# A change to a kernel

A Trainium2 kernel in Tile for eight cores. Each change is traced through the code before it is run; then its result is given, and at the end why.

## The inputs

From the reference program:

~~~python
kernel_name = 'mk_seq_postln_d1_jaxref_r4_a18bfd'
~~~

The reference program's inputs, by name, type and shape, before any split over the cores:

~~~text
L0_attn_x: bfloat16 [4, 1024, 256]
L0_attn_Wq_down: bfloat16 [256, 1024]
L0_attn_Wk_down: bfloat16 [256, 1024]
L0_attn_Wv_down: bfloat16 [256, 1024]
L0_attn_Wq_up_c: bfloat16 [64, 8]
L0_attn_Wq_up_e: bfloat16 [64, 8]
L0_attn_Wk_up_c: bfloat16 [64, 8]
L0_attn_Wk_up_e: bfloat16 [64, 8]
L0_attn_Wv_up: bfloat16 [64, 16]
L0_attn_Wc: bfloat16 [256, 256]
L0_ffn_router_w: bfloat16 [8, 256]
L0_ffn_router_b: bfloat16 [8]
L0_ffn_temperature: bfloat16 [1]
L0_ffn_wg: bfloat16 [8, 256, 512]
L0_ffn_wp: bfloat16 [8, 256, 512]
L0_ffn_wo: bfloat16 [8, 512, 256]
~~~

## The kernel

This version passes the check below. Parts that the changes do not touch are left out, as marked.

~~~python
import math
import ml_dtypes
import numpy as np
import concourse.bass as bass
from concourse import mybir
F32 = mybir.dt.float32
BF16 = mybir.dt.bfloat16
F32R = mybir.dt.float32r
I32 = mybir.dt.int32
AF = mybir.ActivationFunctionType
ALU = mybir.AluOpType
AX = mybir.AxisListType
D_LO = 4.0e-31
D_HI = 1.0e36
def input_shard_spec():
    return {}
def _tables():
    inv = 1.0 / 10000.0 ** (np.arange(0, 8, 2, dtype=np.float32) / np.float32(8.0))
    inv8 = np.concatenate([inv, inv]).astype(np.float32)
    t = np.arange(1024, dtype=np.float32)
    ang = t[:, None] * inv8[None, :]
    sgn = np.where(np.arange(8) % 2 == 0, -1.0, 1.0).astype(np.float32)
    cs = np.concatenate([np.cos(ang), np.sin(ang) * sgn], 1).astype(np.float32)
    ident = np.eye(128, dtype=np.float32)
# ... lines 25 to 28 left out
    par = []
# ... lines 30 to 33 left out
    par = np.stack(par, 0)
    fb = np.concatenate([np.tile(t[None, :], (128, 1)), np.arange(128)[:, None]], 1)
    return ident.astype(ml_dtypes.bfloat16), par.astype(np.float32), fb.astype(np.float32)
def _plain(tc, nc, ins, out_d, fb_d, env):
    wk, ident, identf, kcs, ones = env["wk"], env["ident"], env["identf"], env["kcs"], env["ones"]
# ... lines 39 to 42 left out
    ):
        def ps2(dtype=F32):
            return fbp.tile([128, 1024 if dtype == F32 else 2048], dtype, name="fbps", tag="fbps")
        tab = fb.tile([128, 1025], F32, name="tab")
        nc.sync.dma_start(out=tab[:], in_=fb_d[:, :])
        ST = fb.tile([128, 48], BF16, name="fST")
        pieces = [("k_up_c", 16, 8), ("k_up_e", 24, 8), ("v_up", 32, 16), ("q_up_c", 0, 8), ("q_up_e", 8, 8)]
        for n, c0, w in pieces:
            nc.sync.dma_start(out=ST[:, c0:c0 + w], in_=ins["L0_attn_W" + n][:, :].unsqueeze(0).to_broadcast([2, 64, w]))
        WU = fb.tile([128, 3, 32], F32, name="fWU")
# ... lines 53 to 57 left out
        WCf = fb.tile([128, 2, 256], F32, name="fWC")
        nc.vector.tensor_copy(WCf[:], env["WC"][:])
        RWT = fb.tile([128, 2, 8], F32, name="fRWT")
# ... lines 61 to 64 left out
        X = fb.tile([128, 8, 256], BF16, name="fX")
        XT = fb.tile([128, 2, 1024], BF16, name="fXT")
        V8 = fb.tile([128, 8, 16, 16], F32, name="fV8")
        T4 = [h_[:].bitcast(F32).rearrange("p (g n) -> p g n", g=4) for h_ in env["H"]]
        X1 = fb.tile([128, 8, 256], F32, name="fX1")
        X1T = fb.tile([128, 2, 1024], BF16, name="fX1T")
        S8 = fb.tile([128, 8, 8], F32, name="fS8")
        GM = fb.tile([128, 8, 8], F32, name="fGM")
        MB = fb.tile([128, 1024], F32, name="fMB")
        row = fb.tile([128, 1], F32, name="frow")
        with tc.For_i(0, 4, 1) as b:
# ... lines 76 to 81 left out
            QK = fb.tile([128, 2, 8, 16, 16], F32, name="fQK", tag="fA")
            QKV = [QK[:, 0], QK[:, 1], V8[:]]
            for t, nm in enumerate("qkv"):
                wd = fb.tile([128, 2, 1024], BF16, name="fWD", tag="fWD")
                nc.sync.dma_start(out=wd[:], in_=ins["L0_attn_W%s_down" % nm].rearrange("(k p) n -> p k n", p=128))
                for m in range(8):
# ... lines 88 to 92 left out
                    lat = fb.tile([128, 1024], F32, name="flat", tag="big", bufs=2)
# ... lines 94 to 99 left out
            for t in range(2):
                for n in range(8):
                    pad = fb.tile([128, 16, 32], F32, name="fpad", tag="fpad", bufs=2)
# ... lines 103 to 106 left out
                    t2 = fb.tile([128, 16, 8], F32, name="ft2", tag="ft2", bufs=2)
# ... lines 108 to 119 left out
            with tc.For_i(0, 8, 1) as i:
                QI = fb.tile([128, 4, 128], F32, name="fQI", tag="fQI")
# ... lines 122 to 124 left out
                Y = fb.tile([128, 256], F32, name="fY", tag="fY")
                for h in range(16):
# ... lines 127 to 131 left out
                    sb = fb.tile([128, 1024], F32, name="fsb", tag="big", bufs=2)
                    nc.vector.scalar_tensor_tensor(sb[:], pS[:], 0.25, MB[:], ALU.mult, ALU.add)
                    mx = fb.tile([128, 4], F32, name="fmx", tag="fmx", bufs=2)
# ... lines 135 to 142 left out
                    PT = fb.tile([128, 1024], F32, name="fPT", tag="fPT")
# ... lines 144 to 149 left out
                def transposed(src, name, dtype=F32):
                    pt = ps2()
                    for k in range(2):
                        nc.tensor.transpose(pt[:, k * 128:(k + 1) * 128], src[:, k * 128:(k + 1) * 128], identf)
                    o = fb.tile([128, 2, 128], F32, name=name, tag=name)
                    nc.vector.tensor_copy(o[:], pt[:, 0:256].rearrange("p (k n) -> p k n", k=2))
                    return o
                YT = transposed(Y, "fYT")
# ... lines 158 to 160 left out
                pre = fb.tile([128, 256], F32, name="fpre", tag="fpre")
                nc.vector.tensor_copy(pre[:], X[:, bass.ds(i, 1), :].rearrange("p o c -> p (o c)"))
                nc.vector.tensor_tensor(pre[:], pw[:, 0:256], pre[:], ALU.add)
                x1 = fb.tile([128, 256], F32, name="fx1", tag="fx1")
# ... lines 165 to 171 left out
                sr = fb.tile([128, 8], F32, name="fsr", tag="fsr")
# ... lines 173 to 175 left out
            def sm(name, shape):
                return fb.tile([128] + shape, F32, name=name, tag=name)
# ... lines 178 to 195 left out
            for it in range(3):
                if it:
                    nc.vector.tensor_tensor(T[:], K[:], bt(V[:]), ALU.mult)
                    nc.vector.tensor_reduce(R[:], T[:], AX.X, ALU.add)
                    nc.vector.reciprocal(R[:], R[:])
                nc.vector.tensor_tensor(U[:], K[:], be(R[:]), ALU.mult)
                pc = ps2()
                nc.tensor.matmul(pc[:, 0:64], lhsT=ones[:], rhs=U[:].rearrange("p t e -> p (t e)"), start=True, stop=True)
                nc.vector.tensor_reduce(V[:], pc[:, 0:64].rearrange("p (t e) -> p e t", t=8), AX.X, ALU.add)
                nc.vector.reciprocal(V[:], V[:])
            nc.vector.tensor_tensor(U[:], U[:], bt(V[:]), ALU.mult)
            top, gs, ts = sm("ftop", [8, 8]), sm("fgs", [8]), sm("fts", [8])
            nc.vector.tensor_reduce(gs[:], U[:], AX.X, ALU.add)
            nc.vector.tensor_scalar_add(gs[:], gs[:], 1e-8)
            nc.vector.reciprocal(gs[:], gs[:])
            nc.vector.tensor_tensor(U[:], U[:], be(gs[:]), ALU.mult)
            for t in range(8):
                nc.vector.max(top[:, t, :], U[:, t, :])
            nc.vector.tensor_tensor(ts[:].unsqueeze(2), top[:, :, 0:1], top[:, :, 1:2], ALU.add)
            nc.vector.tensor_scalar_add(ts[:], ts[:], 1e-8)
            nc.vector.reciprocal(ts[:], ts[:])
            nc.vector.tensor_tensor(GM[:], U[:], top[:, :, 1:2].to_broadcast([128, 8, 8]), ALU.is_ge)
            nc.vector.tensor_tensor(GM[:], GM[:], U[:], ALU.mult)
            nc.vector.tensor_tensor(GM[:], GM[:], be(ts[:]), ALU.mult)
            WO = fb.tile([128, 4, 8, 256], BF16, name="fWO", tag="fA")
            for e in range(8):
                nc.sync.dma_start(out=WO[:, :, e, :], in_=ins["L0_ffn_wo"][e].rearrange("(k p) n -> p k n", p=128))
            with tc.For_i(0, 8, 1) as i:
                xi = fb.tile([128, 2, 128], BF16, name="fxi", tag="fxi")
                nc.vector.tensor_copy(xi[:], X1T[:, :, bass.ds(i * 128, 128)])
                gi = fb.tile([128, 8], F32, name="fgi", tag="fgi")
                nc.vector.tensor_copy(gi[:], GM[:, bass.ds(i, 1), :].rearrange("p o e -> p (o e)"))
                acc = fb.tile([128, 256], F32, name="facc", tag="facc")
                nc.vector.tensor_scalar_mul(acc[:], X1[:, bass.ds(i, 1), :].rearrange("p o c -> p (o c)"), 2.0)
                for e in range(8):
                    pg = ps2()
                    for w, W in enumerate((env["WG"], env["WP"])):
                        for f in range(4):
                            for k in range(2):
                                nc.tensor.matmul(pg[:, w * 512 + f * 128:w * 512 + (f + 1) * 128], lhsT=W[:, k, e, f * 128:(f + 1) * 128],
                                                 rhs=xi[:, k, :], start=k == 0, stop=k == 1)
                    gr = fb.tile([128, 512], BF16, name="fgr", tag="fgr", bufs=2)
                    nc.scalar.activation(gr[:], pg[:, 0:512], AF.Relu)
                    hh = fb.tile([128, 512], BF16, name="fhh", tag="fhh", bufs=2)
                    nc.vector.tensor_tensor(hh[:], pg[:, 512:1024], gr[:], ALU.mult)
                    po = ps2()
                    for f in range(4):
                        nc.tensor.matmul(po[:, 0:256], lhsT=hh[:, f * 128:(f + 1) * 128], rhs=WO[:, f, e, :], start=f == 0, stop=f == 3)
                    nc.vector.scalar_tensor_tensor(acc[:], po[:, 0:256], gi[:, e:e + 1], acc[:], ALU.mult, ALU.add)
                ob = fb.tile([128, 256], BF16, name="fob", tag="fob")
                layernorm([ob[:]], [acc[:]])
                nc.sync.dma_start(out=out_d[bass.ds(b, 1), bass.ds(i * 128, 128), :].rearrange("o n c -> (o n) c"), in_=ob[:])
def kernel(tc, ins, outs):
    nc = tc.nc
# ... lines 250 to 253 left out
    par_d = nc.inline_tensor(par_np, name="par_tab")
    x_d = ins["L0_attn_x"]
    out_d = outs[0]
    pid = nc.partition_id()
    batch = pid // 2
    par = pid % 2
    with (
        tc.sbuf_pool(name="cst", bufs=1) as cst,
        tc.sbuf_pool(name="work", bufs=2) as wk,
    ):
        nc.scalar.preload_act_table_set("natural_log_exp_and_others")
        stc = tc.sbuf_pool(name="stp", bufs=1)
        stp = stc.__enter__()
        pp = [None]
        def mm(dtype=F32):
            n = 512 if dtype == F32 else 1024
            return pp[0].tile([128, n], dtype, name="mm", tag="mm")
        mm_ctx = tc.psum_pool(name="mmp", bufs=3)
        pp[0] = mm_ctx.__enter__()
        sc_ctx = tc.psum_pool(name="sc", bufs=2)
        scp = sc_ctx.__enter__()
        acc_ctx = tc.psum_pool(name="acc", bufs=1)
        accp = acc_ctx.__enter__()
        def big(dtype=F32):
            return scp.tile([128, 1024 if dtype == F32 else 2048], dtype, name="sc", tag="sc")
        warm = cst.tile([128, 512], BF16, name="warm")
        nc.vector.memset(warm[:], 0.0)
        wps = accp.tile([128, 512], F32, name="acc", tag="acc")
        for _ in range(9):
            nc.tensor.matmul(wps[:], lhsT=warm[:, 0:128], rhs=warm[:], start=True, stop=True)
        H = [cst.tile([128, 8192], BF16, name="H%d" % t) for t in range(2)]
        X = H[0][:, 6144:8192].rearrange("p (n c) -> p n c", n=8)
        WD = {n: H[0][:, 2048 * m:2048 * (m + 1)].rearrange("p (k n) -> p k n", k=2) for m, n in enumerate("kvq")}
        KP = H[1][:].rearrange("p (g n) -> p g n", g=8)
        xb = x_d[bass.ds(batch, 1), :, :].rearrange("o (n p) c -> p (o n) c", p=128)
        identt = cst.tile([128, 128], BF16, name="identt")
        wd_src = {n: ins["L0_attn_W%s_down" % n].rearrange("(k p) n -> p k n", p=128) for n in "kvq"}
        nc.scalar.dma_start(out=identt[:], in_=ident_d[:, :])
        nc.sync.dma_start(out=WD["k"], in_=wd_src["k"])
        ident = identt[:]
        ST = stp.tile([128, 48], BF16, name="ST")
        pieces = [("k_up_c", 16, 8), ("k_up_e", 24, 8), ("v_up", 32, 16), ("q_up_c", 0, 8), ("q_up_e", 8, 8)]
        for n, c0, w in pieces:
            nc.scalar.dma_start(out=ST[:, c0:c0 + w], in_=ins["L0_attn_W" + n][:, :].unsqueeze(0).to_broadcast([2, 64, w]))
        nc.sync.dma_start(out=WD["v"], in_=wd_src["v"])
        nc.sync.dma_start(out=X[:, 0:4, :], in_=xb[:, 0:4, :])
        nc.sync.dma_start(out=WD["q"], in_=wd_src["q"])
        XQ = cst.tile([128, 4, 256], BF16, name="XQ")
        xq_src = x_d[bass.ds(batch, 1), :, :].rearrange("o (i j two) c -> two j (o i) c", i=4, two=2)
        nc.scalar.dma_start(out=XQ[:], in_=xq_src[bass.ds(par, 1), :, :, :].rearrange("o j i c -> (o j) i c"))
        part = cst.tile([128, 708], F32, name="part")
        nc.sync.dma_start(out=part[:], in_=par_d[bass.ds(par, 1), :, :].rearrange("o p n -> (o p) n"))
        maskt = part[:, 0:384]
        qcs = part[:, 384:448].rearrange("p (i c) -> p i c", i=4)
        kcs = part[:, 448:576].rearrange("p (i c) -> p i c", i=8)
        identf = part[:, 576:704]
        nc.sync.dma_start(out=X[:, 4:8, :], in_=xb[:, 4:8, :])
        WC = cst.tile([128, 2, 256], BF16, name="WC")
        nc.gpsimd.dma_start(out=WC[:], in_=ins["L0_attn_Wc"].rearrange("(k p) n -> p k n", p=128))
        RW = cst.tile([8, 256], BF16, name="RW")
        nc.gpsimd.dma_start(out=RW[:], in_=ins["L0_ffn_router_w"][:, :])
        RB = cst.tile([128, 16], BF16, name="RB")
        nc.gpsimd.dma_start(out=RB[:, 0:8], in_=ins["L0_ffn_router_b"][:].unsqueeze(0).to_broadcast([128, 8]))
        nc.gpsimd.dma_start(out=RB[:, 8:9], in_=ins["L0_ffn_temperature"][:].unsqueeze(0).to_broadcast([128, 1]))
        WG = cst.tile([128, 2, 8, 512], BF16, name="WG")
        WP = cst.tile([128, 2, 8, 512], BF16, name="WP")
        for e in range(8):
            nc.sync.dma_start(out=WG[:, :, e, :], in_=ins["L0_ffn_wg"][e].rearrange("(k p) n -> p k n", p=128))
            nc.sync.dma_start(out=WP[:, :, e, :], in_=ins["L0_ffn_wp"][e].rearrange("(k p) n -> p k n", p=128))
        WU = stp.tile([128, 3, 32], BF16, name="WU")
        nc.vector.memset(WU[:], 0.0)
        for n, c0 in ((0, 16), (1, 32), (2, 0)):
            for hh in range(2):
                sl = slice(64 * hh, 64 * hh + 64)
                nc.vector.tensor_copy(WU[sl, n, 16 * hh:16 * hh + 16], ST[sl, c0:c0 + 16])
        NT = 4
        TR = [stp.tile([128, 16, 64], BF16, name="TR%d" % r) for r in range(NT + 4)]
# ... lines 331 to 333 left out
        for i in range(4):
            nc.vector.memset(TR[NT + i][:, :, 49:64], 0.0)
            nc.vector.tensor_copy(TR[NT + i][:, :, 48:49], part[:, 704 + i:705 + i].unsqueeze(1).to_broadcast([128, 16, 1]))
        VA = stp.tile([128, 8, 16, 64], F32R, name="VA")
        for kb in range(8):
# ... lines 339 to 342 left out
        NP = 4
        Pring = [stp.tile([128, 2, 512], F32R, name="P%d" % r) for r in range(NP)]
        ones = cst.tile([128, 128], F32, name="ones")
        nc.gpsimd.memset(ones[:], 1.0)
        epsb = cst.tile([128, 1], F32, name="epsb")
        nc.gpsimd.memset(epsb[:], 1e-5)
        XT = stp.tile([128, 2, 1024], BF16, name="XT")
        XQT = stp.tile([128, 2, 512], BF16, name="XQT")
        WKV = stp.tile([128, 2, 2, 512], BF16, name="WKV")
        WQ = stp.tile([128, 2, 2, 256], BF16, name="WQ")
        QP = stp.tile([128, 8, 512], BF16, name="QP")
        KL = [(k, l) for k in range(2) for l in range(2)]
        def xt4(dst, src):
            ps = mm(BF16)
            for k in range(2):
                for n in range(4):
                    nc.tensor.transpose(ps[:, (k * 4 + n) * 128:(k * 4 + n + 1) * 128], src[:, n, k * 128:(k + 1) * 128], ident)
            nc.vector.tensor_copy(dst, ps[:].rearrange("p (k n) -> p k n", k=2))
        def fold_t(n):
            wdt = stp.tile([128, 8, 256], BF16, name="WDT" + n, tag="WDT", bufs=2)
            ps = big(BF16)
            for m in range(8):
                for k in range(2):
                    nc.tensor.transpose(ps[:, (m * 2 + k) * 128:(m * 2 + k + 1) * 128],
                                        WD[n][:, k, m * 128:(m + 1) * 128], ident)
            for q in range(2):
                eng = nc.vector.tensor_copy if q == 0 else nc.scalar.copy
                eng(wdt[:, q * 4:(q + 1) * 4, :], ps[:, q * 1024:(q + 1) * 1024].rearrange("p (m c) -> p m c", m=4))
            return wdt
        def fold_m(wdt, u, dst):
            ps = mm()
            for k in range(2):
                for m in range(8):
                    nc.tensor.matmul(ps[:, k * 256 + m * 32:k * 256 + (m + 1) * 32], lhsT=wdt[:, m, k * 128:(k + 1) * 128],
                                     rhs=WU[:, u, :], start=True, stop=True)
            p3 = ps[:].rearrange("p (k c) -> p k c", k=2)
            nc.scalar.copy(dst[:, :, 0, :], p3)
            nc.vector.tensor_tensor(dst[:, :, 1, :], p3, dst[:, :, 0, :], ALU.subtract)
        tr = [0, 0]
        def project(isq, i):
            ps = mm() if isq or i >= 4 else big()[:, 0:512]
            if isq:
                for n, (k, l) in enumerate(KL):
                    nc.tensor.matmul(ps[:, 0:256], lhsT=XQT[:, k, i * 128:(i + 1) * 128], rhs=WQ[:, k, l, :], start=n == 0, stop=n == 3)
                cs, dst = qcs[:, i, :], QP[:, :, i * 128:(i + 1) * 128]
            else:
                for n, (k, l) in enumerate(KL):
                    nc.tensor.matmul(ps[:, 0:512], lhsT=XT[:, k, i * 128:(i + 1) * 128], rhs=WKV[:, k, l, :], start=n == 0, stop=n == 3)
                cs, dst = kcs[:, i, :], KP[:, :, i * 128:(i + 1) * 128]
            yield
            src = ps[:, 0:256].rearrange("p (h d) -> p h d", h=16)
            f = wk.tile([128, 16, 16], F32, name="f32", bufs=4)
            t2 = wk.tile([128, 16, 8], F32, name="t2", bufs=4)
            nc.scalar.copy(f[:, :, 0:8], src[:, :, 0:8])
            nc.vector.tensor_tensor(f[:, :, 8:16], src[:, :, 8:16], cs[:, 0:8].unsqueeze(1).to_broadcast([128, 16, 8]), ALU.mult)
            e2 = src[:, :, 8:16].rearrange("p h (a two) -> p h a two", two=2)
            o2 = t2[:].rearrange("p h (a two) -> p h a two", two=2)
            s2 = cs[:, 8:16].rearrange("p (a two) -> p a two", two=2)
            for w in range(2):
                nc.vector.tensor_tensor(o2[:, :, :, w], e2[:, :, :, 1 - w], s2[:, :, w].unsqueeze(1).to_broadcast([128, 16, 4]), ALU.mult)
            nc.gpsimd.tensor_tensor(f[:, :, 8:16], f[:, :, 8:16], t2[:], ALU.add)
            if not isq:
                pv = ps[:, 256:512].rearrange("p (r a d) -> p r a d", a=2, d=16)
                va = VA[:, i, :, :].rearrange("p (r a) c -> p r a c", a=2)
                nc.scalar.copy(va[:, :, 0, 0:16], pv[:, :, 0, :])
                nc.scalar.copy(va[:, :, 1, 32:48], pv[:, :, 1, :])
            yield
            T = TR[NT + i] if isq else TR[tr[0] % NT]
            tr[0] += 0 if isq else 1
            lo, dup = (16, 32) if isq else (32, 16)
            his = T[:, :, 0:2 * dup].rearrange("p h (s c) -> p s h c", s=2)[:, :, :, 0:16]
            nc.scalar.copy(his, f[:].unsqueeze(1).to_broadcast([128, 2, 16, 16]))
            yield
            nc.gpsimd.tensor_tensor(T[:, :, lo:lo + 16], f[:], T[:, :, 0:16], ALU.subtract)
            yield
            ps = mm(BF16)
            for p in range(8):
                nc.tensor.transpose(ps[:, p * 128:(p + 1) * 128], T[:, 2 * p:2 * p + 2, :].rearrange("p h c -> p (h c)"), ident)
            yield
            pv = ps[:].rearrange("p (g n) -> p g n", g=8)
            tr[1] += 1
            if tr[1] % 3:
                nc.vector.tensor_copy(dst, pv)
            else:
                nc.scalar.copy(dst, pv)
            yield
        def together(gens):
            while gens:
                nxt = []
                for g_ in gens:
                    try:
                        next(g_)
                        nxt.append(g_)
                    except StopIteration:
                        pass
                gens = nxt
                yield
        def skew(gens):
            gens, active = list(gens), []
            while gens or active:
                if gens:
                    active.append(gens.pop(0))
                for g_ in list(active):
                    if next(g_, "end") == "end":
                        active.remove(g_)
                yield
        def run(gen):
            for _ in gen:
                pass
        def xq(hf):
            nc.gpsimd.tensor_copy(XQT[:, :, hf * 256:(hf + 1) * 256].unsqueeze(3),
                                  XT[:, :, hf * 512:(hf + 1) * 512].rearrange("p k (j two) -> p k j two", two=2)[:, :, :, bass.ds(par, 1)])
        wk_t = fold_t("k")
        xt4(XT[:, :, 0:512], X[:, 0:4, :])
# ... lines 457 to 465 left out
        RWT = cst.tile([128, 2, 8], BF16, name="RWT")
        ITEMP = cst.tile([128, 1], F32, name="ITEMP")
        def router_setup():
            ps = mm(BF16)
            for k in range(2):
                nc.tensor.transpose(ps[:, k * 8:(k + 1) * 8], RW[:, k * 128:(k + 1) * 128], ident[0:8, 0:8])
            nc.vector.tensor_copy(RWT[:], ps[:, 0:16].rearrange("p (k e) -> p k e", k=2))
            nc.vector.tensor_scalar_max(ITEMP[:], RB[:, 8:9], 0.1)
            nc.vector.reciprocal(ITEMP[:], ITEMP[:])
        X1 = cst.tile([128, 4, 256], F32, name="X1")
        X1T = cst.tile([128, 2, 512], BF16, name="X1T")
        S = cst.tile([128, 40], F32, name="S")
        DEN = cst.tile([128, 64], F32, name="DEN")
        def layernorm(outs_, ins_):
            n = len(outs_)
            st = wk.tile([128, n, 6], F32, name="bn%d" % n)
            mv = wk.tile([128, n, 2], F32, name="mv%d" % n)
            for j in range(n):
                nc.vector.bn_stats(st[:, j, :], ins_[j])
            for j in range(n):
                nc.vector.bn_aggr(mv[:, j, :], st[:, j, :])
            rs = wk.tile([128, n], F32, name="rs%d" % n)
            nc.scalar.activation(rs[:].unsqueeze(2), mv[:, :, 1:2], AF.Ln, bias=epsb[:])
            nc.scalar.activation(rs[:], rs[:], AF.Exp, scale=-0.5)
            for j in range(n):
                nc.vector.tensor_scalar(outs_[j], ins_[j], mv[:, j, 0:1], rs[:, j:j + 1], ALU.subtract, ALU.mult)
        def post(hf, YT):
            i0 = 2 * hf
            pss = [mm(), mm()]
            for j in range(2):
                for p in range(8):
                    nc.tensor.transpose(pss[j][:, p * 64:(p + 1) * 64], YT[:, p, j * 128:(j + 1) * 128], identf[0:64, 0:64])
            yield
            yf = wk.tile([128, 2, 256], F32, name="yf", bufs=1)
            rc = wk.tile([128, 32], F32, name="rc")
            den = DEN[:, i0 * 16:(i0 + 2) * 16]
            for j in range(2):
                av = pss[j][:].rearrange("p (h d) -> p h d", h=16)
                nc.vector.tensor_copy(den[:, j * 16:(j + 1) * 16].unsqueeze(2), av[:, :, 16:17])
                nc.vector.reciprocal(rc[:, j * 16:(j + 1) * 16], den[:, j * 16:(j + 1) * 16])
                nc.vector.tensor_tensor(yf[:, j, :].rearrange("p (h d) -> p h d", h=16), av[:, :, 0:16],
                                        rc[:, j * 16:(j + 1) * 16].unsqueeze(2).to_broadcast([128, 16, 16]), ALU.mult)
            yield
            y = wk.tile([128, 2, 2, 256], BF16, name="y", bufs=1)
            nc.scalar.copy(y[:, 0], yf[:])
            nc.vector.tensor_tensor(y[:, 1], yf[:], y[:, 0], ALU.subtract)
            yield
            ps = mm(BF16)
            for j in range(2):
                for n, (k, l) in enumerate(KL):
                    nc.tensor.transpose(ps[:, (j * 4 + n) * 128:(j * 4 + n + 1) * 128], y[:, l, j, k * 128:(k + 1) * 128], ident)
            yT = wk.tile([128, 1024], BF16, name="yT", bufs=1)
            nc.vector.tensor_copy(yT[:], ps[:])
            yield
            ps = mm()
            for j in range(2):
                for n, (k, l) in enumerate(KL):
                    nc.tensor.matmul(ps[:, j * 256:(j + 1) * 256], lhsT=yT[:, (j * 4 + n) * 128:(j * 4 + n + 1) * 128],
                                     rhs=WC[:, k, :], start=n == 0, stop=n == 3)
            pre = wk.tile([128, 2, 256], F32, name="pre", bufs=1)
            nc.vector.tensor_tensor(pre[:], ps[:].rearrange("p (j c) -> p j c", j=2), XQ[:, i0:i0 + 2, :], ALU.add)
            yield
            layernorm([X1[:, i0 + j, :] for j in range(2)], [pre[:, j, :] for j in range(2)])
            yield
            x16 = wk.tile([128, 2, 2, 256], BF16, name="x16", bufs=1)
            x1v = X1[:, i0:i0 + 2, :]
            nc.scalar.copy(x16[:, 0], x1v)
            nc.vector.tensor_tensor(x16[:, 1], x1v, x16[:, 0], ALU.subtract)
            nc.gpsimd.tensor_tensor(x1v, x1v, x1v, ALU.add)
            yield
            ps = mm(BF16)
            for l in range(2):
                for k in range(2):
                    for j in range(2):
                        n = (l * 2 + k) * 2 + j
                        nc.tensor.transpose(ps[:, n * 128:(n + 1) * 128], x16[:, l, j, k * 128:(k + 1) * 128], ident)
            nc.vector.tensor_copy(X1T[:, :, hf * 256:(hf + 1) * 256], ps[:, 0:512].rearrange("p (k n) -> p k n", k=2))
            xlT = wk.tile([128, 512], BF16, name="xlT", bufs=1)
            nc.vector.tensor_copy(xlT[:], ps[:, 512:1024])
            yield
            ps = mm()
            for j in range(2):
                for n, (k, l) in enumerate(KL):
                    lw = X1T[:, k, hf * 256 + j * 128:hf * 256 + (j + 1) * 128] if l == 0 else xlT[:, k * 256 + j * 128:k * 256 + (j + 1) * 128]
                    nc.tensor.matmul(ps[:, j * 8:(j + 1) * 8], lhsT=lw, rhs=RWT[:, k, :], start=n == 0, stop=n == 3)
            sr = S[:, i0 * 8:(i0 + 2) * 8]
            nc.vector.tensor_tensor(sr.rearrange("p (j e) -> p j e", j=2), ps[:, 0:16].rearrange("p (j e) -> p j e", j=2),
                                    RB[:, 0:8].unsqueeze(1).to_broadcast([128, 2, 8]), ALU.add)
            nc.vector.tensor_scalar_mul(sr, sr, ITEMP[:, 0:1])
            yield
        gpt = [mm]
        def gp(hf):
            for e in range(8):
                for fp in range(2):
                    pair = []
                    for W in (WG, WP):
                        ps = gpt[0]()
                        for f in range(2):
                            for k in range(2):
                                nc.tensor.matmul(ps[:, f * 256:(f + 1) * 256], lhsT=W[:, k, e, (2 * fp + f) * 128:(2 * fp + f + 1) * 128],
                                                 rhs=X1T[:, k, hf * 256:(hf + 1) * 256], start=k == 0, stop=k == 1)
                        pair.append(ps)
                    gr = wk.tile([128, 512], BF16, name="gr")
                    nc.scalar.activation(gr[:], pair[0][:], AF.Relu)
                    o = (e * 4 + 2 * fp) * 256
                    nc.vector.tensor_tensor(H[hf][:, o:o + 512], pair[1][:], gr[:], ALU.mult)
                    yield
        pr = [0]
        def attention(hf, scp, accp, YT, filler):
            c = 4 * hf
            units = [([(kb, 0) for kb in range(n, n + 2)], 0, 0) for n in range(0, c, 2)]
            units.append(([(c + 2, 128), (c, 0)], 0, 256))
            units.append(([(c + 3, 192), (c + 1, 64)], 256, 128))
            if hf:
                units = [units[0], units[2], units[3], units[1]]
            nu = len(units)
            accs = {}
            def scores(p, u):
                blocks, m0, mw = units[u]
                sc = big()[:].rearrange("p (a n) -> p a n", a=2)
                cols = 0
                offs = []
                for kb, qo in blocks:
                    for a in range(2):
                        nc.tensor.matmul(sc[:, a, cols:cols + 256 - qo], lhsT=KP[64 * a:64 * a + 64, p, kb * 128:(kb + 1) * 128],
                                         rhs=QP[64 * a:64 * a + 64, p, hf * 256 + qo:hf * 256 + 256], start=True, stop=True)
                    offs.append(cols)
                    cols += 256 - qo
                P = Pring[pr[0] % NP]
                pr[0] += 1
                nc.scalar.activation(P[:, :, 0:cols], sc[:, :, 0:cols], AF.Exp, scale=0.25)
                if mw:
                    nc.vector.tensor_tensor(P[:, :, 0:mw], P[:, :, 0:mw].bitcast(F32),
                                            maskt[:, m0:m0 + mw].unsqueeze(1).to_broadcast([128, 2, mw]), ALU.mult)
                return p, u, P, offs
            def values(p, u, P, offs):
                if u == 0:
                    accs[p] = accp.tile([128, 512], F32, name="acc", tag="acc")[0:64, :]
                acc = accs[p]
                mms = [(kb, qo, o, a) for (kb, qo), o in zip(units[u][0], offs) for a in range(2)]
                if u == 0:
                    mms.sort(key=lambda z: z[1])
                for n, (kb, qo, o, a) in enumerate(mms):
                    nc.tensor.matmul(acc[:, qo:256], lhsT=VA[:, kb, 2 * p + a, :], rhs=P[:, a, o:o + 256 - qo],
                                     start=u == 0 and n == 0, stop=u == nu - 1 and n == len(mms) - 1)
                if u == nu - 1:
                    nc.vector.tensor_copy(YT[:, p, :], acc[:, 0:256])
                if u == nu - 1 or u == nu // 2 - 1:
                    next(filler, None)
            todo = []
            for p in range(8):
                for u in range(nu):
                    todo.append(scores(p, u))
                    if len(todo) > 2:
                        values(*todo.pop(0))
            while todo:
                values(*todo.pop(0))
            return filler
        def chain(*gens):
            for g_ in gens:
                yield from g_
        if True:
            YT = [stp.tile([64, 8, 256], F32, name="YT%d" % hf, tag="YT") for hf in range(2)]
            fill = skew([project(0, 4), project(0, 5), project(1, 2), project(1, 3), project(0, 6), project(0, 7)])
            attention(0, scp, accp, YT[0], fill)
            run(fill)
            router_setup()
            fill = chain(post(0, YT[0]), gp(0))
            gpa = attention(1, scp, accp, YT[1], fill)
            post_b = post(1, YT[1])
            next(post_b)
        acc_ctx.__exit__(None, None, None)
        sc_ctx.__exit__(None, None, None)
        gp_ctx = tc.psum_pool(name="gpp", bufs=4)
        gpp = gp_ctx.__enter__()
        gpt[0] = lambda: gpp.tile([128, 512], F32, name="gp", tag="gp")
        man = tc.manual_schedule(engines={mybir.EngineType.DVE})
        man.__enter__()
        for _ in post_b:
            next(gpa, None)
        stc.__exit__(None, None, None)
        hp_ = tc.sbuf_pool(name="hp", bufs=1)
        hpool = hp_.__enter__()
        WO = hpool.tile([128, 4, 8, 256], BF16, name="WO")
        for e in range(8):
            nc.sync.dma_start(out=WO[:, :, e, :], in_=ins["L0_ffn_wo"][e].rearrange("(k p) n -> p k n", p=128))
        SX = cst.tile([128, 48], F32, name="SX")
        EV = cst.tile([128, 8, 48], F32, name="EV")
        GM = cst.tile([128, 4, 8], F32, name="GM")
        FLAG = cst.tile([1, 1], I32, name="FLAG")
        sk_ctx = tc.psum_pool(name="sk", bufs=1)
        skp = sk_ctx.__enter__()
        small = [0]
        def sm(shape):
            small[0] += 1
            return wk.tile([128] + shape, F32, name="sm%d" % small[0], bufs=1)
        def sinkhorn():
# ... lines 663 to 665 left out
            nc.vector.tensor_reduce(rm[:], s3, AX.X, ALU.max)
            nc.vector.tensor_tensor(sn, s3, rm[:].unsqueeze(2).to_broadcast([128, 4, 8]), ALU.subtract)
            nc.scalar.activation(E1[:], sn, AF.Exp)
            cm = sm([8])
            nc.vector.tensor_reduce(cm[:], sn.rearrange("p t e -> p e t"), AX.X, ALU.max)
            pc = skp.tile([128, 512], F32, name="skps", tag="skps")
            nc.tensor.transpose(pc[0:8, 0:128], cm[:], identf)
            yield
            ok, ok2 = sm([64]), sm([64])
            nc.vector.tensor_scalar(ok[:], DEN[:], D_LO, None, ALU.is_ge)
            nc.vector.tensor_scalar(ok2[:], DEN[:], D_HI, None, ALU.is_le)
            c1 = sm([8])
            nc.vector.tensor_reduce(c1[0:8, 0:1], pc[0:8, 0:128], AX.X, ALU.max)
            nc.vector.tensor_scalar_mul(c1[0:8, :], identf[0:8, 0:8], c1[0:8, 0:1])
            pb = skp.tile([128, 512], F32, name="skps", tag="skps")
            nc.tensor.matmul(pb[:, 0:8], lhsT=ones[0:8, :], rhs=c1[0:8, :], start=True, stop=True)
            nc.vector.tensor_reduce(SX[:, 32:36], E1[:], AX.X, ALU.add)
            nc.vector.reciprocal(SX[:, 32:36], SX[:, 32:36])
            nc.vector.tensor_tensor(ok[:], ok[:], ok2[:], ALU.mult)
            ok3 = sm([32])
            nc.vector.tensor_scalar(ok3[:], S[:, 0:32], 0.0, 0.0, ALU.mult, ALU.is_equal)
            nc.vector.tensor_tensor(ok[:, 0:32], ok[:, 0:32], ok3[:], ALU.mult)
            nc.vector.tensor_reduce(SX[:, 44:45], ok[:], AX.X, ALU.min)
            nc.vector.memset(SX[:, 45:48], 0.0)
            nc.vector.tensor_copy(SX[:, 36:44], pb[:, 0:8])
            yield
            with tc.collective(replica_groups=groups, shared_outs=[EV[:]], sems=1) as cc:
                (recv,) = cc.sems
                n = cc.remote_dma_broadcast_einops(EV[:], SX[:], remote_sem=recv, repeat="R p f -> S p R f")
                cc.wait_inc(recv, n, acquire=[EV[:]])
            yield
            yield
            yield
            other = nc.s_assert_within(pid + 1 - 2 * par, 0, 7)
            ev = EV[:, bass.ds(other, 1), :].rearrange("p o c -> p (o c)")
            cmx = sm([8])
            nc.vector.tensor_tensor(cmx[:], ev[:, 36:44], SX[:, 36:44], ALU.max)
            R = sm([8])
            nc.vector.tensor_copy(R[:, 4:8], ev[:, 32:36])
            nc.vector.tensor_copy(R[:, 0:4], SX[:, 32:36])
            K = sm([8, 8])
            cb = cmx[:].unsqueeze(1).to_broadcast([128, 4, 8])
            nc.vector.tensor_tensor(K[:, 0:4, :], sn, cb, ALU.subtract)
            nc.vector.tensor_tensor(K[:, 4:8, :], ev[:, 0:32].rearrange("p (t e) -> p t e", t=4), cb, ALU.subtract)
            nc.scalar.activation(K[:], K[:], AF.Exp)
            yield
            for it in range(3):
                U = sm([8, 8])
                nc.vector.tensor_tensor(U[:], K[:], R[:].unsqueeze(2).to_broadcast([128, 8, 8]), ALU.mult)
                ps = skp.tile([128, 512], F32, name="skps", tag="skps")
                nc.tensor.matmul(ps[:, 0:64], lhsT=ones[:], rhs=U[:].rearrange("p t e -> p (t e)"), start=True, stop=True)
                yield
                V = sm([8])
                nc.vector.tensor_reduce(V[:], ps[:, 0:64].rearrange("p (t e) -> p e t", t=8), AX.X, ALU.add)
                nc.vector.reciprocal(V[:], V[:])
                if it == 2:
                    break
                T = sm([8, 8])
                nc.vector.tensor_tensor(T[:], K[:], V[:].unsqueeze(1).to_broadcast([128, 8, 8]), ALU.mult)
                yield
                R = sm([8])
                nc.vector.tensor_reduce(R[:], T[:], AX.X, ALU.add)
                nc.vector.reciprocal(R[:], R[:])
            G = sm([4, 8])
            nc.vector.tensor_tensor(G[:], U[:, 0:4, :], V[:].unsqueeze(1).to_broadcast([128, 4, 8]), ALU.mult)
# ... lines 731 to 746 left out
            ps = skp.tile([128, 512], F32, name="skps", tag="skps")
# ... lines 748 to 757 left out
        OUTB = [hpool.tile([128, 256], BF16, name="OUTB%d" % t) for t in range(4)]
        EO = [hpool.tile([128, 8, 256], BF16, name="EO%d" % t) for t in range(4)]
# ... lines 760 to 779 left out
        with tc.If(nc.values_load(FLAG[0:1, 0:1], min_val=0, max_val=1) != 0):
            _plain(tc, nc, ins, out_d, fb_d, dict(cst=cst, wk=wk, ident=ident, identf=identf, kcs=kcs, WC=WC, RW=RW, RB=RB,
                                                  WG=WG, WP=WP, ones=ones, ITEMP=ITEMP, layernorm=layernorm, H=H))
~~~

## The check

Each version is built for the chip and then run in the instruction-level simulator with its race detector on. The run must end, and the outputs must be finite and agree with the reference within bounds. A version can fail by a data race, a semaphore race, a deadlock, NaN or inf, wrong values, a read of memory that it has not written, or a refusal by the build. The simulator fills memory that was never written with NaN and refuses most reads of bytes that still belong to an earlier tile. Tile gives a tile its slot at its first write; tiles of one tag take their slots in the order in which the code first writes them, while other ready work may be reordered; a deadlock over slots is found when the kernel is built. The race detector takes semaphore waits and drains, with what follows from them, as order. Queue order serves between TensorE's matmuls and transposes, except in the row-tile case below; on another engine it does not order a compute instruction's write after an earlier compute instruction's read, whatever the distance. It also counts as data races, when nothing orders them, two engines on one PSUM bank and 32-partition quadrant, reads included; two matmuls from different row tiles of one tiling mode into one bank and quadrant; and two Pool instructions in which different Q7 cores both read or both write the same 16 partitions, the cores being counted from each operand's start partition. A wait on an engine's compute instruction covers its earlier compute instructions. Most reads of SBUF or PSUM bytes last written under another tensor's name are refused, padding included.

## Change 1, to the kernel above

~~~diff
--- before.py
+++ after.py
@@ -288,19 +288,20 @@
         xb = x_d[bass.ds(batch, 1), :, :].rearrange("o (n p) c -> p (o n) c", p=128)
         identt = cst.tile([128, 128], BF16, name="identt")
         wd_src = {n: ins["L0_attn_W%s_down" % n].rearrange("(k p) n -> p k n", p=128) for n in "kvq"}
+        ident = identt[:]
+        ST = stp.tile([128, 48], BF16, name="ST")
+        def st_load(eng, n, c0, w):
+            eng.dma_start(out=ST[:, c0:c0 + w], in_=ins["L0_attn_W" + n][:, :].unsqueeze(0).to_broadcast([2, 64, w]))
         nc.scalar.dma_start(out=identt[:], in_=ident_d[:, :])
         nc.sync.dma_start(out=WD["k"], in_=wd_src["k"])
-        ident = identt[:]
-        ST = stp.tile([128, 48], BF16, name="ST")
-        pieces = [("k_up_c", 16, 8), ("k_up_e", 24, 8), ("v_up", 32, 16), ("q_up_c", 0, 8), ("q_up_e", 8, 8)]
-        for n, c0, w in pieces:
-            nc.scalar.dma_start(out=ST[:, c0:c0 + w], in_=ins["L0_attn_W" + n][:, :].unsqueeze(0).to_broadcast([2, 64, w]))
+        st_load(nc.scalar, "k_up_c", 16, 8)
+        st_load(nc.scalar, "k_up_e", 24, 8)
+        st_load(nc.scalar, "v_up", 32, 16)
+        nc.sync.dma_start(out=X[:, 0:4, :], in_=xb[:, 0:4, :])
         nc.sync.dma_start(out=WD["v"], in_=wd_src["v"])
-        nc.sync.dma_start(out=X[:, 0:4, :], in_=xb[:, 0:4, :])
         nc.sync.dma_start(out=WD["q"], in_=wd_src["q"])
-        XQ = cst.tile([128, 4, 256], BF16, name="XQ")
-        xq_src = x_d[bass.ds(batch, 1), :, :].rearrange("o (i j two) c -> two j (o i) c", i=4, two=2)
-        nc.scalar.dma_start(out=XQ[:], in_=xq_src[bass.ds(par, 1), :, :, :].rearrange("o j i c -> (o j) i c"))
+        st_load(nc.scalar, "q_up_c", 0, 8)
+        st_load(nc.scalar, "q_up_e", 8, 8)
         part = cst.tile([128, 708], F32, name="part")
         nc.sync.dma_start(out=part[:], in_=par_d[bass.ds(par, 1), :, :].rearrange("o p n -> (o p) n"))
         maskt = part[:, 0:384]
@@ -308,6 +309,9 @@
         kcs = part[:, 448:576].rearrange("p (i c) -> p i c", i=8)
         identf = part[:, 576:704]
         nc.sync.dma_start(out=X[:, 4:8, :], in_=xb[:, 4:8, :])
+        XQ = cst.tile([128, 4, 256], BF16, name="XQ")
+        xq_src = x_d[bass.ds(batch, 1), :, :].rearrange("o (i j two) c -> two j (o i) c", i=4, two=2)
+        nc.scalar.dma_start(out=XQ[:], in_=xq_src[bass.ds(par, 1), :, :, :].rearrange("o j i c -> (o j) i c"))
         WC = cst.tile([128, 2, 256], BF16, name="WC")
         nc.gpsimd.dma_start(out=WC[:], in_=ins["L0_attn_Wc"].rearrange("(k p) n -> p k n", p=128))
         RW = cst.tile([8, 256], BF16, name="RW")
@@ -489,38 +493,39 @@
             nc.scalar.activation(rs[:], rs[:], AF.Exp, scale=-0.5)
             for j in range(n):
                 nc.vector.tensor_scalar(outs_[j], ins_[j], mv[:, j, 0:1], rs[:, j:j + 1], ALU.subtract, ALU.mult)
+        yTs = [cst.tile([128, 8, 128], BF16, name="yT%d" % hf) for hf in range(2)]
+        def post1(hf, k, YT):
+            ps = mm()
+            for j in range(2):
+                for p in range(4):
+                    n = j * 4 + p
+                    nc.tensor.transpose(ps[:, n * 64:(n + 1) * 64], YT[:, 4 * k + p, j * 128:(j + 1) * 128], identf[0:64, 0:64])
+            yield
+            av = ps[:].rearrange("p (g d) -> p g d", g=16)
+            rc = wk.tile([128, 16], F32, name="rc")
+            den = DEN[:, hf * 32 + k * 16:hf * 32 + (k + 1) * 16]
+            nc.vector.tensor_copy(den.unsqueeze(2), av[:, :, 16:17])
+            nc.vector.reciprocal(rc[:], den)
+            yf = wk.tile([128, 16, 16], F32, name="yf")
+            nc.vector.tensor_tensor(yf[:], av[:, :, 0:16], rc[:].unsqueeze(2).to_broadcast([128, 16, 16]), ALU.mult)
+            yield
+            y = wk.tile([128, 2, 256], BF16, name="y")
+            yf2 = yf[:].rearrange("p g d -> p (g d)")
+            nc.scalar.copy(y[:, 0], yf2)
+            nc.vector.tensor_tensor(y[:, 1], yf2, y[:, 0], ALU.subtract)
+            yield
+            ps = mm(BF16)
+            for j in range(2):
+                for l in range(2):
+                    nc.tensor.transpose(ps[:, (j * 2 + l) * 128:(j * 2 + l + 1) * 128], y[:, l, j * 128:(j + 1) * 128], ident)
+            nc.vector.tensor_copy(yTs[hf][:, 4 * k:4 * k + 4, :].rearrange("p a n -> p (a n)"), ps[:, 0:512])
+            yield
         def post(hf, YT):
             i0 = 2 * hf
-            pss = [mm(), mm()]
-            for j in range(2):
-                for p in range(8):
-                    nc.tensor.transpose(pss[j][:, p * 64:(p + 1) * 64], YT[:, p, j * 128:(j + 1) * 128], identf[0:64, 0:64])
-            yield
-            yf = wk.tile([128, 2, 256], F32, name="yf", bufs=1)
-            rc = wk.tile([128, 32], F32, name="rc")
-            den = DEN[:, i0 * 16:(i0 + 2) * 16]
-            for j in range(2):
-                av = pss[j][:].rearrange("p (h d) -> p h d", h=16)
-                nc.vector.tensor_copy(den[:, j * 16:(j + 1) * 16].unsqueeze(2), av[:, :, 16:17])
-                nc.vector.reciprocal(rc[:, j * 16:(j + 1) * 16], den[:, j * 16:(j + 1) * 16])
-                nc.vector.tensor_tensor(yf[:, j, :].rearrange("p (h d) -> p h d", h=16), av[:, :, 0:16],
-                                        rc[:, j * 16:(j + 1) * 16].unsqueeze(2).to_broadcast([128, 16, 16]), ALU.mult)
-            yield
-            y = wk.tile([128, 2, 2, 256], BF16, name="y", bufs=1)
-            nc.scalar.copy(y[:, 0], yf[:])
-            nc.vector.tensor_tensor(y[:, 1], yf[:], y[:, 0], ALU.subtract)
-            yield
-            ps = mm(BF16)
-            for j in range(2):
-                for n, (k, l) in enumerate(KL):
-                    nc.tensor.transpose(ps[:, (j * 4 + n) * 128:(j * 4 + n + 1) * 128], y[:, l, j, k * 128:(k + 1) * 128], ident)
-            yT = wk.tile([128, 1024], BF16, name="yT", bufs=1)
-            nc.vector.tensor_copy(yT[:], ps[:])
-            yield
             ps = mm()
             for j in range(2):
                 for n, (k, l) in enumerate(KL):
-                    nc.tensor.matmul(ps[:, j * 256:(j + 1) * 256], lhsT=yT[:, (j * 4 + n) * 128:(j * 4 + n + 1) * 128],
+                    nc.tensor.matmul(ps[:, j * 256:(j + 1) * 256], lhsT=yTs[hf][:, k * 4 + j * 2 + l, :],
                                      rhs=WC[:, k, :], start=n == 0, stop=n == 3)
             pre = wk.tile([128, 2, 256], F32, name="pre", bufs=1)
             nc.vector.tensor_tensor(pre[:], ps[:].rearrange("p (j c) -> p j c", j=2), XQ[:, i0:i0 + 2, :], ALU.add)
@@ -532,17 +537,18 @@
             nc.scalar.copy(x16[:, 0], x1v)
             nc.vector.tensor_tensor(x16[:, 1], x1v, x16[:, 0], ALU.subtract)
             nc.gpsimd.tensor_tensor(x1v, x1v, x1v, ALU.add)
-            yield
-            ps = mm(BF16)
+            xlT = wk.tile([128, 512], BF16, name="xlT", bufs=1)
             for l in range(2):
+                ps = mm(BF16)
                 for k in range(2):
                     for j in range(2):
-                        n = (l * 2 + k) * 2 + j
+                        n = k * 2 + j
                         nc.tensor.transpose(ps[:, n * 128:(n + 1) * 128], x16[:, l, j, k * 128:(k + 1) * 128], ident)
-            nc.vector.tensor_copy(X1T[:, :, hf * 256:(hf + 1) * 256], ps[:, 0:512].rearrange("p (k n) -> p k n", k=2))
-            xlT = wk.tile([128, 512], BF16, name="xlT", bufs=1)
-            nc.vector.tensor_copy(xlT[:], ps[:, 512:1024])
-            yield
+                if l == 0:
+                    nc.vector.tensor_copy(X1T[:, :, hf * 256:(hf + 1) * 256], ps[:, 0:512].rearrange("p (k n) -> p k n", k=2))
+                else:
+                    nc.vector.tensor_copy(xlT[:], ps[:, 0:512])
+                yield
             ps = mm()
             for j in range(2):
                 for n, (k, l) in enumerate(KL):
@@ -599,6 +605,7 @@
                                             maskt[:, m0:m0 + mw].unsqueeze(1).to_broadcast([128, 2, mw]), ALU.mult)
                 return p, u, P, offs
             def values(p, u, P, offs):
+                nonlocal filler
                 if u == 0:
                     accs[p] = accp.tile([128, 512], F32, name="acc", tag="acc")[0:64, :]
                 acc = accs[p]
@@ -610,6 +617,8 @@
                                      start=u == 0 and n == 0, stop=u == nu - 1 and n == len(mms) - 1)
                 if u == nu - 1:
                     nc.vector.tensor_copy(YT[:, p, :], acc[:, 0:256])
+                if hf and p == 4 and u == 0:
+                    filler = chain(post1(1, 0, YT), filler)
                 if u == nu - 1 or u == nu // 2 - 1:
                     next(filler, None)
             todo = []
@@ -630,9 +639,9 @@
             attention(0, scp, accp, YT[0], fill)
             run(fill)
             router_setup()
-            fill = chain(post(0, YT[0]), gp(0))
+            fill = chain(together([post1(0, 0, YT[0]), post1(0, 1, YT[0])]), post(0, YT[0]), gp(0))
             gpa = attention(1, scp, accp, YT[1], fill)
-            post_b = post(1, YT[1])
+            post_b = chain(post1(1, 1, YT[1]), post(1, YT[1]))
             next(post_b)
         acc_ctx.__exit__(None, None, None)
         sc_ctx.__exit__(None, None, None)
~~~

### Trace

1. The hunks in order.
 - Input DMAs: `ident` and `ST` are set up earlier, the `pieces` loop becomes five `st_load` calls, the first half of X is issued before `WD["v"]`, and the load of XQ moves after that of `part`. Buffers: ST, H[0], XQ.
 - New `yTs` (two cst tiles, [128, 8, 128] BF16) and `post1(hf, k, YT)`; mm slots, wk tags rc, yf, y, and DEN.
 - `post` loses its first four stages and reads `yTs[hf]`.
 - The x16 transposes take one mm tile per l.
 - `values` gains `nonlocal filler` and puts `post1(1, 0, YT)` in front at p == 4.
 - The call site uses `together` for half 0 and chains `post1(1, 1)` with `post(1)`.

2. Loads. ST is still written at columns 16:24, 24:32, 32:48, 0:8 and 8:16, which is all 48, so the `WU[sl, n, 16 * hh:...]` copies read nothing unwritten. In H[0], WD k/v/q occupy 0:2048, 2048:4096 and 4096:6144, and X occupies 6144:8192; the reordered DMAs are disjoint, and Tile tracks their readers. The same `xq_src` still fills all 128 partitions of XQ. Its reader, `XQ[:, i0:i0 + 2, :]` in `post`, comes much later. `pieces` has no later printed use in `kernel`. The Trainium skill's DMA page says that issuing engines share the same 16 DMA engines and only the completion semaphore orders data; Tile places those waits, so the new order carries no meaning.

3. Shapes in `post1`. The index n = j*4+p runs 0..7, at `ps[:, n * 64:(n + 1) * 64]`, so 512 fp32 columns, one bank, all written. `p (g d)` with g=16 gives d=32. A 64-wide block holds two heads: VA puts values at 0:16 and 32:48, and column 16 of each 32 was read as the denominator before too. Thus g = j*8 + 2p + a. `yf` [128, 16, 16] flattened is j*128 + 32p + 16a + d, which is channel k*128 + 32p + 16a + d for token group j. The slice `y[:, l, j * 128:(j + 1) * 128]` is therefore channel block k.

4. Is the transposed data read back under the right index? The write goes to `yTs[hf][:, 4 * k:4 * k + 4, :]` from slots j*2+l; the read is `yTs[hf][:, k * 4 + j * 2 + l, :]` against `WC[:, k, :]`. First: k=0, j=0, l=0 is index 0. Last: k=1, j=1, l=1 is index 7. These agree. Only `ps[:, 0:512]` of the BF16 tile is read, and four transposes fill it.

5. DEN. The slice starts at hf*32 + k*16: 0, 16, 32, 48, covering all 64 columns. Order inside a half is now (k, j, ...) instead of (j, h). The printed consumer compares each element with `D_LO` and `D_HI`, multiplies the first 32 by `ok3`, and takes a minimum per partition, so a permutation is harmless. The left-out part of `sinkhorn` may name DEN again; that cannot be read.

6. YT slot. Both YT tiles carry `tag="YT"` in `stp`, bufs=1, so YT[1] can take its slot only after every read of YT[0]. Does splitting `post1` leave a YT[0] read after YT[1]'s first write? In attention(1), nu = 4. For p=0 the filler runs at u=1 and u=3, while the first `tensor_copy(YT[:, p, :], ...)` comes at u=3, before that second call. The first `next` on `together` advances both generators to their first yield, so all 16 transposes of YT[0] are traced at u=1. A sequential chain would have left the k=1 reads behind the write, but `for g_ in gens: ... next(g_)` takes both. There is no slot cycle.

7. Filler trips. Each `post1` has 4 yields; `together` adds one empty yield when both end, so 5. p=0..3 give 8 steps: 5 of `together` and 3 of `post(0)` (pre, layernorm, and x16 with l=0). At p=4, u=0 the filler becomes `chain(post1(1, 0, YT), filler)`. Steps at p=4 and p=5 are its four stages, p=6 gives l=1 and the router scores, and p=7 gives two steps of gp(0). `nonlocal filler` binds the parameter of `attention`, and `return filler` gives back the new chain.

8. Is YT[1][:, 0:4] written before `post1(1, 0)` reads it? `todo` is a FIFO, so values(3, 3) copies pair 3 before values(4, 0) installs the generator; its transposes are traced at values(4, 1). Later copies write pairs 4..7, disjoint. `next(post_b)` after the attention traces the transposes of pairs 4..7, before `stc.__exit__`, so no read of `stp` moves beyond the pool's end. `yTs` is in cst, so it outlives `stp`.

9. mm slots, three banks. `together` opens two tiles, consumed in its second step; its fourth step opens and drains one tile each. `post(0)` pauses after l=0 with that ps already copied; only x16 and xlT stay open, and `post1(1, 0)` uses neither. Within the l loop each ps is copied before the next use can need it. gp opens a pair and drains it in the step. After the attention, `next(post_b)` holds one mm tile; gp takes the `gp` pool by then, and 3 + 4 + 1 banks is 8. Under `manual_schedule` for DVE the trace order has each consumer after its producer, so no DVE instruction waits for the data of one behind it.

10. wk slots. rc, yf and y now take the default two slots; the two generators in `together` use one each, and (1,0) and (1,1) come after their last readers. pre, x16 and xlT have one slot, and `post(1)` starts only after `post(0)` ended at p=6.

11. gp count. `for _ in post_b` runs 8 trips as before (9 yields less one), but gp(0) now stands at 2 + 8 = 10 of 16 steps instead of 7 + 8 = 15. The old code also left one step, so the left-out tail must drain `gpa`; how it does so cannot be read.

12. Space at the `stp` peak, in bytes. stp: ST and WU 288, TR 16384, VA 32768, Pring 16384, XT 4096, XQT 2048, WKV 4096, WQ 2048, QP 8192, WDT 8192, YT 8192: 102688. cst: H 32768, WG and WP 32768, XQ 2048, part 2832, X1 4096, X1T 2048, EV 1536, yTs 4096, the rest about 4140: about 86330. wk: f32 and t2 6144, yf 2048, rc 128, y 2048, pre 2048, x16 2048, xlT 1024, gr 2048, the small tiles near 3600: about 21100. The sum is near 210100. The Trainium skill's SBUF page gives about 208 KiB usable, 212992. The change adds 4096 − 2048 (yT) − 128 (rc), 1920 in all. It fits by the printed lines with under 3 KiB left; unseen tiles could narrow that.

13. Operands. The new Vector operations have at most one PSUM input: `av` with `rc`, or a plain copy. GpSimd gets no PSUM operand. The BF16 transposes write BF16 PSUM at unit step and even lengths, where the Trainium skill's PSUM page says each element lands at its own address.

14. Weighing. The riskiest new access is the read of the single-slot YT[0] beside YT[1]'s first write; `together` advancing both halves in one step closes it. What remains is thin SBUF room and the unseen drain of `gpa`. No fault follows from the printed lines, so the forecast is a pass.

Verdict before the run: it passes the check (chance of passing: 85 in 100).

### Result

The version passed the check.

## Why change 1 passed

A near version read memory that it had not written, or went out of bounds:

~~~text
concourse.bass_interp.WorkerFailure: Worker process crashed during simulation: 1 (exit code 1), 2 (exit code 1), 3 (exit code 1), 4 (exit code 1), 5 (exit code 1), 6 (exit code 1), 7 (exit code 1), 8 (exit code 1)
Worker 1 raised RuntimeError: Attempt to read data for sbuf tensor yT1_544 (id: 61) accessed memory that's uninitialized
(The other workers' errors are in this exception's `raised`, and on stderr.)
~~~

From that version to this one (the hunks that bear on the fault; 2 others are left out):

~~~diff
--- before.py
+++ after.py
@@ -602,4 +606,5 @@
                 return p, u, P, offs
             def values(p, u, P, offs):
+                nonlocal filler
                 if u == 0:
                     accs[p] = accp.tile([128, 512], F32, name="acc", tag="acc")[0:64, :]
@@ -613,4 +618,6 @@
                 if u == nu - 1:
                     nc.vector.tensor_copy(YT[:, p, :], acc[:, 0:256])
+                if hf and p == 4 and u == 0:
+                    filler = chain(post1(1, 0, YT), filler)
                 if u == nu - 1 or u == nu // 2 - 1:
                     next(filler, None)
~~~

The weakest place is the first half of `yTs[1]`. `post(1, YT[1])` reads all eight slots through `yTs[hf][:, k * 4 + j * 2 + l, :]`, while `post_b = chain(post1(1, 1, YT[1]), post(1, YT[1]))` writes only slots 4 to 7. Slots 0 to 3 depend on `filler = chain(post1(1, 0, YT), filler)` alone, which needs `nonlocal filler`. It is installed at p == 4, u == 0, after pairs 0 to 3 have been copied into YT. The filler advances at u = 1 and u = 3, so the four stages of `post1(1, 0)` fall in p = 4 and p = 5, before `post_b` starts.

The near version lacks those lines. Nothing printed there then writes `yTs[1][:, 0:4]`, and the message names `yT1_544` as "uninitialized". The message does not name the reading instruction; likely it is the matmul in `post` with k = 0. The 2 hunks left out are not printed; they shift the later lines by four, as the two load hunks of change 1 do, so they are likely the load reordering, which touches no yT tile. The deciding rule, that most reads of SBUF or PSUM need an earlier write of those bytes under the same tile's name, comes from the check and the message.

YT's single slot holds as well: `together` traces all 16 transposes of YT[0] before YT[1]'s first copy. Its removal was not run.

On a chip. No chip run of this version is shown, and a pass in the simulator leaves that open.

The trace in hindsight. The forecast was right. Steps 4, 7 and 8 decided it: the index match, the four stages at p = 4 and p = 5, and the YT copies before them. Step 14 ranked the YT slot first and did not name the coverage of `yTs[1]`.

Step 9 is false in a detail: "only x16 and xlT stay open". At that pause only l = 0 has run, and xlT is first written at l = 1, so it holds no slot yet.

The other counts recompute: 5 `together` steps, 8 trips, 10 of 16 gp steps, 102688 bytes of stp. Steps 5 and 11 met left-out lines; step 12 rests partly on an estimate and covers only the stp peak, not the fallback pool. The pass settles these for the build and simulator.

To carry over. When one stage is split into halves that different generators run, list for each half of the shared tile which generator writes it, and check that this generator is actually installed and run to its last step before the reader is traced.
